# A change to a kernel

A Trainium2 kernel in raw Bass. Each change is traced through the code before it is run; then its result is given, and at the end why.

## The inputs

From the reference program:

~~~python
kernel_name = 'mk_conv_seq_d4_conv_nhwc768_r2_fec910'
~~~

The reference program's inputs, by name, type and shape:

~~~text
x: float32 [2, 64, 64, 384]
L0_conv_w1: float32 [2, 8, 48, 48]
L0_conv_b1: float32 [2, 8, 48]
L0_conv_w2: float32 [2, 8, 48, 48]
L0_conv_b2: float32 [2, 8, 48]
L1_conv_w1: float32 [2, 8, 48, 48]
L1_conv_b1: float32 [2, 8, 48]
L1_conv_w2: float32 [2, 8, 48, 48]
L1_conv_b2: float32 [2, 8, 48]
L2_conv_w1: float32 [8, 48, 48, 2]
L2_conv_b1: float32 [8, 48, 2]
L2_conv_w2: float32 [8, 48, 48, 2]
L2_conv_b2: float32 [8, 48, 2]
L3_conv_w1: float32 [2, 8, 48, 48]
L3_conv_b1: float32 [2, 8, 48]
L3_conv_w2: float32 [2, 8, 48, 48]
L3_conv_b2: float32 [2, 8, 48]
~~~

## The kernel

This version passes the check below. Parts that the changes do not touch are left out, as marked.

~~~python
import numpy as np
B, H, W, C = 2, 64, 64, 384
NB = 8
BS = C // NB
P = 128
NT = C // P
HP = H // 2
KW = W // 2 + 1
Q = 64
TOK = H * W
MODES = KW * H
BANK = 512
UNIT = 2 * BANK
UNITS = 4
HALF = 64
ROWS = HALF + BS
PAIRS = NB // 2
LAMBDA = 0.01
GROUPS = [7, 7, 7, 6, 6]
PASS_GROUPS = len(GROUPS)
PASSES = 2 * B
PASS_C = C // 2
PASS_PAIRS = PAIRS // 2
PASS_STEPS = PASS_GROUPS * PASS_PAIRS
PASS_ROWS = PASS_PAIRS * ROWS
STEPS = 2 * PASS_STEPS
ALL_STEPS = B * STEPS
ALL_GROUPS = PASSES * PASS_GROUPS
STEP_COLS = 2 * H * max(GROUPS)
ITEMS = 2 * PASS_GROUPS
X_PARTS = 4
X_HP = HP // X_PARTS
S1_UNITS = 2 * X_PARTS
FLIP_UNITS = 4
FLIP_HP = HP // FLIP_UNITS
FOLD = C // 2
FOLD_ROWS = FOLD // 2
Y_SLOTS = 3
STAGE_SLOTS, BM_SLOTS, D_SLOTS, TURN_SLOTS, AN_SLOTS = 3, 3, 2, 2, 2
# ... lines 40 to 42 left out
OUT_SLOTS = 4
PREP_OPERANDS, PREP_STEPS = 10, 18
PREP_ROUND = 10
A_ROUNDS, C_ROUNDS = ALL_STEPS + 6, ALL_STEPS + L3_LAG + 3
def step_of(s):
    m = s % STEPS
    q = m % PASS_STEPS // PASS_PAIRS
    return q, m // PASS_STEPS * PASS_PAIRS + m % PASS_PAIRS, sum(GROUPS[:q]), GROUPS[q]
def step_at(i, q, g):
    return i * STEPS + g // PASS_PAIRS * PASS_STEPS + q * PASS_PAIRS + g % PASS_PAIRS
def group_of(e):
    q = e % PASS_GROUPS
    return e // PASS_GROUPS, q, sum(GROUPS[:q]), GROUPS[q]
def columns_of(e):
    _, q, k0, nk = group_of(e)
    return (0, nk - 1) if q == 0 else (k0 - 1, k0 + nk - 1)
def bank_columns(e, part, half):
    c0, c1 = columns_of(e)
    lo, hi = ((0, 4), (4, c1 - c0))[part]
    mid = lo + (hi - lo + 1) // 2
    return ((lo, mid), (mid, hi))[half]
# ... lines 64 to 72 stand in the diff
        if r < ALL_STEPS:
            o += [("S2", r)]
        if 0 <= r - 4 < ALL_STEPS:
            o += [("TA", r - 4)]
        for p in range(1, PASSES):
            if 0 <= r - first_transform_round(p) < X_PARTS:
                o += [("S1", p, 2 * (r - first_transform_round(p)))]
        for p in range(PASSES - 1):
            if 0 <= r - flip_round(p) < FLIP_UNITS:
                o += [("6A", p, 0, r - flip_round(p))]
        if 0 <= r - 1 < ALL_STEPS:
            o += [("S3", r - 1)]
        if 0 <= r - 6 < 2 * ALL_GROUPS:
            o += [("5A", (r - 6) // 2, (r - 6) % 2)]
        if 0 <= r - 2 < ALL_STEPS:
            o += [("S4", r - 2)]
        for p in range(1, PASSES):
            if 0 <= r - first_transform_round(p) < X_PARTS:
                o += [("S1", p, 2 * (r - first_transform_round(p)) + 1)]
        for p in range(PASSES - 1):
            if 0 <= r - flip_round(p) < FLIP_UNITS:
                o += [("6A", p, 1, r - flip_round(p))]
        if r == PREP_ROUND:
            o += [("PR",)]
# ... lines 97 to 104 stand in the diff
            if 2 <= z + 1 < ITEMS:
                o += [("CF", z + 1, 0)]
            o += [("H2", z, 0)]
        if z >= 2:
            o += [("CI", z - 2, 0)]
        if z < ITEMS:
            o += [("H1", z, 2), ("H1", z, 3)]
            if 2 <= z + 1 < ITEMS:
                o += [("CF", z + 1, 1)]
        if z >= 2:
            o += [("CI", z - 2, 1)]
        if z < ITEMS:
            o += [("H2", z, 1)]
    for r in range(C_ROUNDS):
        if r < ALL_STEPS:
            o += [("3L2", r)]
        if 0 <= r - L3_LAG - 3 < 2 * ALL_GROUPS:
            o += [("5C", (r - L3_LAG - 3) // 2, (r - L3_LAG - 3) % 2)]
        if 0 <= r - L3_LAG < ALL_STEPS:
            o += [("3L3", r - L3_LAG)]
        if r < ALL_STEPS:
            o += [("4L2", r)]
        for p in range(PASSES - 1):
            if 0 <= r - last_inverse_round(p) < S1_UNITS:
                o += [("6C", p, r - last_inverse_round(p))]
        if 0 <= r - L3_LAG < ALL_STEPS:
            o += [("4L3", r - L3_LAG)]
        if 0 <= r - L3_LAG - 1 < ALL_STEPS:
            o += [("TC", r - L3_LAG - 1)]
    o += [("6C", PASSES - 2, v) for v in range(C_ROUNDS - last_inverse_round(PASSES - 2), S1_UNITS)]
    o += [("6C", PASSES - 1, v) for v in range(S1_UNITS)]
    return o
class Plan:
    VECTOR = {"PR", "TA"}
    SCALAR = {"S2", "S3", "H1", "3L2", "3L3", "TC"}
# ... lines 140 to 150 left out
def constants():
# ... lines 152 to 169 left out
    h = np.array([HP * j + X_HP // 2 * x + m for x in range(2 * X_PARTS) for j in range(2) for m in range(X_HP // 2)])
    none = np.zeros_like(re)
    def by_part(re, im):
        return np.stack([re[h].reshape(2 * X_PARTS, -1, 2 * H), im[h].reshape(2 * X_PARTS, -1, 2 * H)], 1).reshape(P, 2 * H)
# ... lines 174 to 176 left out
    for s in (sh, -sh):
        zr, zi = np.concatenate([ch, -s]), np.concatenate([s, ch])
        none = np.zeros_like(zr)
        inv.append([np.stack([a.reshape(P, 2, HP), b.reshape(P, 2, HP)], 2).reshape(P, P)
# ... lines 181 to 199 left out
    for m in range(2):
        for col in range(P):
            kc = BS * (2 * m + col // HALF) + col % HALF
            for part, of in enumerate((cos, sin)):
                w = 64 * of(n * kc, C)
                w[FOLD] *= 0.5
                for t in range(2):
                    rows = FOLD_ROWS + t
                    fwd_c[0:rows, t, part, m, col] = w[t * FOLD_ROWS:t * FOLD_ROWS + rows]
                if col % HALF <= BS:
                    inv_c[col, m, part] = of(n * kc, C) / (B * H * W * C / 32)
    parts = {"dft_w": dft_w, "identity": np.eye(P), "dft_h": dft_h, "inv_h": inv_h, "inv_h_flip": inv_h_flip,
             "inv_w": inv_w, "inv_w_flip": inv_w_flip}
    parts = {n: a.reshape(P, -1).astype(np.float32) for n, a in parts.items()}
    return parts, fwd_c.reshape(FOLD_ROWS + 1, -1).astype(np.float32), inv_c.reshape(P, -1).astype(np.float32)
STAGE_COLS = X_HP * PASS_ROWS
W3, W4 = 2 * PAIRS * ROWS, NB * 2 * HALF
FWD, INV, V3, V4 = 2 * 2 * 2 * P, 2 * 2 * (FOLD + 1), 2 * PAIRS * ROWS, NB * HALF
def build(nc, x, consts, fwd_c_dram, inv_c_dram, conv_w3, conv_w4, conv_bias, l1_w3, l1_bias, l1_q, l1_e, l1_t,
# ... lines 219 to 227 left out
    with ctx:
        def sb(name, n):
            return ctx.enter_context(nc.sbuf_tensor(name, [P, n], F32))
        def sem(name):
            return ctx.enter_context(nc.semaphore(name))
        def dram(name, shape):
            return nc.dram_tensor(name, shape, F32, kind="Internal").ap()
        spectrum = dram("spectrum", (B, C + 1, KW, 2, H))
        flipped = dram("flipped", (B, C, MODES))
        update = dram("update", (B, 2, FOLD + 1, MODES))
        rows_along_w = dram("rows_along_w", (PASSES, P, HP, PASS_ROWS))
        rows_along_h = dram("rows_along_h", (2 * PASSES, 4, HP, HP, PASS_C))
        first_mix = dram("first_mix", (P, V3))
        second_mix = dram("second_mix", (ROWS, V4))
        X_AT, STAGE_AT = 0, X_PARTS * X_HP * PASS_C
        BM_AT, BM_COLS = STAGE_AT + STAGE_SLOTS * STAGE_COLS, max(GROUPS) * PASS_ROWS
        TURN_COLS = max(GROUPS) * PASS_C
        G_COLS = HP * PASS_C
# ... lines 246 to 248 left out
        RG = sb("RG", 2 * G_COLS)
# ... lines 250 to 263 left out
        def X(k):
            at = X_AT + k * X_HP * PASS_C
            return RX[:, at:at + X_HP * PASS_C]
        def stage(p, k):
            at = STAGE_AT + (p * X_PARTS + k) % STAGE_SLOTS * STAGE_COLS
            return RX[:, at:at + STAGE_COLS]
        def Bm(e):
            at = BM_AT + e % BM_SLOTS * BM_COLS
            lo, hi = columns_of(e)
            return RX[:, at:at + (hi - lo) * PASS_ROWS].rearrange("p (k r) -> p k r", r=PASS_ROWS)
        def D(e):
            at = e % D_SLOTS * TURN_COLS
            return RD[:, at:at + GROUPS[e % PASS_GROUPS] * PASS_C].rearrange("p (k c) -> p k c", c=PASS_C)
        def turned(e):
            at = (D_SLOTS + e % TURN_SLOTS) * TURN_COLS
            lo, hi = columns_of(e)
# ... lines 280 to 301 left out
        OUT_COLS = X_HP * PASS_C
        def out_slot(p, k):
            at = (p * X_PARTS + k) % OUT_SLOTS * OUT_COLS
# ... lines 305 to 312 left out
        def y(m, side):
            n = 2 * 2 * H * GROUPS[m // 2]
            at = m % Y_SLOTS * 4 * STEP_COLS + side * n
# ... lines 316 to 330 left out
        assert Y_SLOTS * 4 * STEP_COLS <= BM_AT and b_at + 2 * PAIRS * N + 2 * N <= BM_AT + BM_SLOTS * BM_COLS
# ... lines 332 to 352 left out
        prep, prep_at, at = {}, {}, 0
        for name, n in (("va0", NB // 2 * BS), ("va1", NB // 2 * BS), ("vn0", NB // 2 * BS), ("vn1", NB // 2 * BS),
                        ("vas", NB // 2 * BS), ("vad", NB // 2 * BS), ("vns", NB // 2 * BS), ("vnd", NB // 2 * BS),
                        ("v", V3), ("q0", NB * ROWS), ("q1", NB * ROWS), ("q", NB * ROWS),
                        ("e0", NB * BS), ("e1", NB * BS), ("d", NB * BS), ("e", NB * BS),
                        ("t0", NB * BS), ("t1", NB * BS), ("w4", V4)):
            prep[name] = RG[:, at:at + n]
            prep_at[name] = at
            at += n
        assert at <= 2 * G_COLS
        psum = ctx.enter_context(nc.psum_tensor("psum", [P, UNITS * UNIT], F32))
        def unit(key):
            at = plan.unit[key] % UNITS * UNIT
            return psum[:, at:at + UNIT]
        def banks(key):
            return unit(key).rearrange("p (a n) -> p a n", a=2)
        filled = sem("filled")
        vec_emptied = sem("vec_emptied")
        act_emptied = sem("act_emptied")
        dft_w_loaded = sem("dft_w_loaded")
        consts_loaded = sem("consts_loaded")
        lambda_set = sem("lambda_set")
# ... lines 375 to 380 stand in the diff
        prep_loaded = sem("prep_loaded")
        prep_zeroed = sem("prep_zeroed")
        prep_step = sem("prep_step")
        prep_stored = sem("prep_stored")
        conv_loaded = [sem(f"conv_loaded{n}") for n in range(3)]
        conv_signed = sem("conv_signed")
        fwd_loaded = sem("fwd_loaded")
        mix_loaded = sem("mix_loaded")
        folded = sem("folded")
        updated = sem("updated")
        modes_stored = [sem(f"modes_stored{s}") for s in range(A_SLOTS)]
        flipped_stored = [sem(f"flipped_stored{s}") for s in range(AN_SLOTS)]
        zero_stored = sem("zero_stored")
        zero_set = sem("zero_set")
        y_loaded = [sem(f"y_loaded{s}") for s in range(Y_SLOTS)]
        y_summed = sem("y_summed")
        y_joined = sem("y_joined")
        an_loaded = [[sem(f"an_loaded{b}{half}") for half in range(2)] for b in range(2)]
        s_folded = sem("s_folded")
        s_joined = sem("s_joined")
        result_stored = [sem(f"result_stored{b}") for b in range(B)]
        modes_loaded = [sem(f"modes_loaded{s}") for s in range(C_SLOTS)]
        update_loaded = [sem(f"update_loaded{s}") for s in range(R_SLOTS)]
        out_stored = [sem(f"out_stored{s}") for s in range(OUT_SLOTS)]
        def wait_filled(eng, key):
            eng.wait_ge(filled, plan.unit[key] + 1)
        def wait_emptied(eng, key):
            if key in plan.vec:
                eng.wait_ge(vec_emptied, plan.vec[key])
            if key in plan.act:
                eng.wait_ge(act_emptied, plan.act[key])
        def wait_modes_stored(eng, s):
            eng.wait_ge(modes_stored[s % A_SLOTS], 32 * (s // A_SLOTS + 1))
        def wait_last_modes_stored(eng):
            for s in range(ALL_STEPS - A_SLOTS, ALL_STEPS):
# ... lines 416 to 428 stand in the diff
        def spectrum_rows(b):
            c0 = b * BS + (b >= NB // 2)
            return slice(c0, c0 + BS)
        def updates_a(s):
            return s + 1
        def c_updates():
            counts, k = {}, ALL_STEPS
            for r in range(ALL_STEPS + L3_LAG):
                if r == 0:
                    for s in (0, 1):
                        k += 1
                        counts["J", s] = k
                if r + 2 < ALL_STEPS:
                    k += 1
                    counts["J", r + 2] = k
                if r < ALL_STEPS:
                    k += 1
                    counts["L2", r] = k
                if r >= L3_LAG:
                    k += 1
                    counts["L3", r - L3_LAG] = k
            return counts
        c_count = c_updates()
        def wait_updated_c(eng, *key):
# ... lines 453 to 458 stand in the diff
            first, n_first = const_at["dft_w"]
            assert first == 0
# ... lines 461 to 478 stand in the diff
            def store_turned(e):
                lo, hi = columns_of(e)
                for x in range(4):
                    sp.dma_start(rows_along_h[group_of(e)[0], x, lo:hi].rearrange("k h c -> h k c"),
                                 turned(e)[x * HP:(x + 1) * HP]).then_inc(turned_stored[e % TURN_SLOTS], 16)
            def wait_g_free(p):
                if p == 0:
                    sp.wait_ge(prep_stored, 32)
                elif p in (2, 3):
                    wait_filled(sp, ("6A", p - 2, PASS_PAIRS - 1, FLIP_UNITS - 1))
                elif p in (4, 5):
                    wait_filled(sp, ("CI", ITEMS - 1, 1))
                elif p in (6, 7):
                    wait_filled(sp, ("6C", p - 6, S1_UNITS - 1))
            def load_g(p):
                wait_g_free(p)
                wait_turned_stored(sp, PASS_GROUPS * (p + 1) - 2)
                wait_turned_stored(sp, PASS_GROUPS * (p + 1) - 1)
# ... lines 497 to 508 stand in the diff
            for k in range(X_PARTS):
                load_x(0, k)
            sp.dma_start(const[:, n_first:], consts[:, n_first:]).then_inc(consts_loaded, 16)
            sp.dma_start(RW[:, 0:W3], conv_w3[0]).then_inc(conv_loaded[0], 16)
            sp.dma_start(RW[0:ROWS, W3:W3 + W4], conv_w4[0]).then_inc(conv_loaded[0], 16)
            sp.dma_start(RW[0:ROWS, W3 + W4:], conv_bias[0]).then_inc(conv_loaded[0], 16)
            sp.dma_start(l1_bias_sb, l1_bias).then_inc(conv_loaded[0], 16)
            def load_prep(name, src):
                parts, n_rows, cols = src.shape
                dst = RG[0:n_rows, prep_at[name]:prep_at[name] + parts * cols]
                sp.dma_start(dst.rearrange("p (a c) -> p a c", c=cols), src.rearrange("a p c -> p a c")
                             ).then_inc(prep_loaded, 16)
            def load_y(m):
                q, i = m // 2, m % 2
                if m >= Y_SLOTS:
                    sp.wait_ge(y_joined, 2 * B * ((m - Y_SLOTS) // 2 + 1))
                for g in range(PAIRS):
                    wait_modes_stored(sp, step_at(i, q, g))
                nk, k0 = GROUPS[q], sum(GROUPS[:q])
                loaded = y_loaded[m % Y_SLOTS]
                for side in range(2):
                    src = spectrum[i, side * FOLD:(side + 1) * FOLD, k0:k0 + nk].rearrange("(t p) k a h -> p t (k a h)", t=2)
                    dst = y(m, side)[0:FOLD_ROWS].rearrange("p t k a h -> p t (k a h)")
                    sp.dma_start(dst, src).then_inc(loaded, 16)
                n = nk * 2 * H
                last = spectrum[i, C:C + 1, k0:k0 + nk].rearrange("c k a h -> c (k a h)")
                at = m % Y_SLOTS * 4 * STEP_COLS
                for part in range(4):
                    sp.dma_start(RX[FOLD_ROWS:FOLD_ROWS + 1, at + part * n:at + (part + 1) * n], last).then_inc(loaded, 16)
            def load_an(z):
                q, b = z // 2, z % 2
                n0, n = sum(GROUPS[:q]) * H, GROUPS[q] * H
                src = flipped[b].rearrange("(g s c) n -> s c g n", s=2, c=BS)
                for half in range(2):
                    g = slice(half * PASS_PAIRS, (half + 1) * PASS_PAIRS)
                    for s in range(2):
                        sp.dma_start(an[b][s * HALF:s * HALF + BS, g, 0:n], src[s, :, g, n0:n0 + n]
                                     ).then_inc(an_loaded[b][half], 16)
            def load_conv(n):
                a = conv_at[n]
                sp.dma_start(a[:, 0:W3], conv_w3[n]).then_inc(conv_loaded[n], 16)
# ... lines 550 to 556 stand in the diff
                load_x(1, k)
            load_prep("q0", l1_q)
            load_prep("e0", l1_e)
            load_prep("t0", l1_t)
# ... lines 561 to 572 stand in the diff
                    load_bm(e)
                if r % 2 == 1 and 0 <= (r - 7) // 2 < ALL_GROUPS:
                    e = (r - 7) // 2
# ... lines 576 to 590 stand in the diff
                    sp.dma_start(v4[0:ROWS], second_mix).then_inc(mix_loaded, 16)
                    sp.dma_start(inv_c, inv_c_dram).then_inc(mix_loaded, 16)
# ... lines 593 to 602 stand in the diff
            load_an(1)
            load_conv(2)
            for z in range(ITEMS - 2):
                wait_filled(sp, ("H1", z, PAIRS - 1))
                load_an(z + 2)
                if z + 4 < ITEMS:
                    load_y(z + 4)
            def load_step(s):
                q, g, k0, nk = step_of(s)
                i = s // STEPS
                if s >= C_SLOTS:
                    wait_filled(sp, ("TC", s - C_SLOTS))
                dst = modes_c(s).rearrange("p (k a h) -> p k a h", a=2, h=H)
                for b in range(2):
                    sp.dma_start(dst[b * HALF:b * HALF + BS], spectrum[i, spectrum_rows(2 * g + b), k0:k0 + nk]
                                 ).then_inc(modes_loaded[s % C_SLOTS], 16)
                if s >= R_SLOTS:
                    wait_updated_c(sp, "J", s - R_SLOTS)
                sp.wait_ge(result_stored[i], 48 * (q + 1))
                dst = update_c(s).rearrange("p (a n) -> p a n", a=2)
                n0, cols = k0 * H, nk * H
                for b in range(2):
                    upper = g // 2
                    c0 = (2 * g + b) * BS - upper * (FOLD - 1)
                    rows = slice(b * HALF, b * HALF + BS)
                    for a in range(2):
                        sp.dma_start(dst[rows, a], update[i, a ^ upper, c0:c0 + BS, n0:n0 + cols]
                                     ).then_inc(update_loaded[s % R_SLOTS], 16)
            sp.wait_ge(y_joined, 2 * ITEMS)
            for r in range(-5, C_ROUNDS):
                if r + 5 < ALL_STEPS:
                    load_step(r + 5)
                e = (r - L3_LAG - 4) // 2
                if r % 2 == 0 and 0 <= e < ALL_GROUPS:
                    for part in range(2):
                        wait_emptied(sp, ("5C", e, part))
                    store_turned(ALL_GROUPS + e)
# ... lines 640 to 646 stand in the diff
        def _(pool):
            def store_an(p, g):
                wait_emptied(pool, ("6A", p, g, FLIP_UNITS - 1))
                c0 = p % 2 * PASS_C + g * (PASS_C // 2)
                pool.dma_start(flipped[p // 2, c0:c0 + PASS_C // 2], AN(p, g)
                               ).then_inc(flipped_stored[(p * PASS_PAIRS + g) % AN_SLOTS], 16)
            for m in range(STAGE_SLOTS):
                at = STAGE_AT + m * STAGE_COLS
                pad = RX[:, at:at + STAGE_COLS].rearrange("p (m r) -> p m r", r=ROWS)[:, :, BS:HALF]
                nc.gpsimd.memset(pad, 0.0).then_inc(pads_zeroed, 1)
            zeros = RN[0:KW, 0:2 * H]
            nc.gpsimd.memset(zeros, 0.0).then_inc(zero_set, 1)
# ... lines 659 to 664 stand in the diff
                s = r - 3
                if 0 <= s < ALL_STEPS:
                    i, (q, g, k0, nk) = s // STEPS, step_of(s)
                    stored = modes_stored[s % A_SLOTS]
                    src = modes_a(s).rearrange("p (k a h) -> p k a h", a=2, h=H)
                    pool.wait_ge(updated, updates_a(s))
                    for b in range(2):
                        pool.dma_start(spectrum[i, spectrum_rows(2 * g + b), k0:k0 + nk], src[b * HALF:b * HALF + BS]
                                       ).then_inc(stored, 16)
                if r == PREP_ROUND + 1:
                    pool.wait_ge(prep_step, PREP_STEPS)
                    pool.dma_start(first_mix, prep["v"]).then_inc(prep_stored, 16)
                    pool.dma_start(second_mix, prep["w4"][0:ROWS]).then_inc(prep_stored, 16)
                for p in range(PASSES - 1):
                    if r == flip_round(p) + FLIP_UNITS:
                        for g in range(PASS_PAIRS):
                            store_an(p, g)
            for g in range(PASS_PAIRS):
                store_an(PASSES - 1, g)
            for z in range(ITEMS):
                q, b = z // 2, z % 2
                n0, n = sum(GROUPS[:q]) * H, GROUPS[q] * H
                for t in range(2):
                    wait_emptied(pool, ("CI", z, t))
                for sign in range(2):
                    dst = update[b, sign, 0:FOLD, n0:n0 + n].rearrange("(t p) n -> p t n", t=2)
                    pool.dma_start(dst, result[b][0:FOLD_ROWS, :, sign, 0:n]).then_inc(result_stored[b], 16)
                last = update[b, :, FOLD:FOLD + 1, n0:n0 + n].rearrange("s c n -> c s n")
                pool.dma_start(last, result[b][FOLD_ROWS:FOLD_ROWS + 1, 1, :, 0:n]).then_inc(result_stored[b], 16)
            for p in range(PASSES):
                for k in range(X_PARTS):
                    wait_emptied(pool, ("6C", p, 2 * k))
                    wait_emptied(pool, ("6C", p, 2 * k + 1))
                    pool.dma_start(out[p, k], out_slot(p, k)).then_inc(out_stored[(p * X_PARTS + k) % OUT_SLOTS], 16)
            for s in range(OUT_SLOTS):
                pool.wait_ge(out_stored[s], 16 * (PASSES * X_PARTS // OUT_SLOTS))
        @block.tensor
        def _(pe):
# ... lines 703 to 707 left out
            def s1(p, v):
                key, k = ("S1", p, v), v // 2
# ... lines 710 to 713 left out
                for to in range(2):
                    at = (to * X_HP // 2 + v % 2 * 2) * PASS_C
# ... lines 716 to 741 left out
            def mix_first(key, layer, n, src):
# ... lines 743 to 745 left out
                for a in range(2):
                    for b in range(2):
                        rows = slice(b * HALF, b * HALF + BS)
                        dst = bank[0:ROWS, b * BANK:b * BANK + nk * H].rearrange("p (k h) -> p k h", h=H)
                        mm = nc.tensor.matmul(dst, w3[layer][rows, a, g], src[rows, :, a], start=a == 0, stop=a == 1)
# ... lines 751 to 762 left out
            def turn(key, n, src):
# ... lines 764 to 769 left out
            def s5(key, matrix, stage, first):
                _, e, part = key
                if part == 0:
# ... lines 773 to 775 left out
                for half in range(2):
                    lo, hi = bank_columns(e, part, half)
                    dst = bank[:, half * BANK:half * BANK + (hi - lo) * PASS_C].rearrange("p (k c) -> p k c", c=PASS_C)
                    d = D(first + e)
                    if e % PASS_GROUPS == 0 and lo == 0:
                        nc.tensor.matmul(dst[:, 0], matrix[:, P:2 * P], d[:, 0], start=True, stop=False)
                        nc.tensor.matmul(dst[:, 0], matrix[:, 2 * P:3 * P], d[:, 1], start=False, stop=True)
                        mm = nc.tensor.matmul(dst[:, 1:], matrix[:, 0:P], d[:, 2:hi + 1], start=True, stop=True)
                    else:
                        at = lo + (e % PASS_GROUPS == 0)
                        mm = nc.tensor.matmul(dst, matrix[:, 0:P], d[:, at:at + hi - lo], start=True, stop=True)
# ... lines 787 to 798 left out
            def s6c(key):
                _, p, v = key
                if v == 0:
                    pe.wait_ge(g_loaded[p % 2], g_uses(PASSES + p))
                bank = take(key)
                n, k = 2 * PASS_C, v // 2
                for to in range(2):
                    h = k * X_HP + to * X_HP // 2 + v % 2 * 2
                    for j in range(2):
                        rows = slice(j * HALF, (j + 1) * HALF)
                        dst = bank[to * HALF:(to + 1) * HALF, j * BANK:j * BANK + n].rearrange("p (h c) -> p h c", c=PASS_C)
                        mm = nc.tensor.matmul(dst, inv_w[rows], G(p)[rows, h:h + 2], start=True, stop=True)
                mm.then_inc(filled, 1)
            def cf(z, m):
# ... lines 813 to 816 left out
                for part in range(2):
                    for t in range(2):
                        rows = slice(0, FOLD_ROWS + t)
                        mm = nc.tensor.matmul(bank[:, part * BANK:part * BANK + n], fwd_c_view[rows, t, part, m],
                                              uv[d][rows, part, t, 0:n], start=t == 0, stop=t == 1)
                mm.then_inc(filled, 1)
            def h1(z, g):
                key, q, b = ("H1", z, g), z // 2, z % 2
# ... lines 825 to 837 left out
            def h2(z, h):
                key, q = ("H2", z, h), z // 2
                n = GROUPS[q] * H
                wait_emptied(pe, ("H1", z, 2 * h + 1))
# ... lines 842 to 848 left out
            def ci(z, h):
# ... lines 850 to 854 left out
                for part in range(2):
                    for g in range(2):
                        mm = nc.tensor.matmul(bank[0:FOLD_ROWS + h, part * BANK:part * BANK + n],
                                              inv_c_view[:, g, part, cols], s_sum[b][:, part, g, 0:n],
# ... lines 859 to 861 left out
            for key in plan.order:
                stage = key[0]
                if stage == "S1":
# ... lines 865 to 878 left out
                elif stage == "TA":
                    _, s = key
                    pe.wait_ge(updated, updates_a(s))
                    turn(key, s, modes_a(s))
                elif stage == "5A":
                    s5(key, cst("inv_h_flip"), "TA", 0)
                elif stage == "6A":
# ... lines 886 to 890 left out
                elif stage == "H1":
                    h1(*key[1:])
                elif stage == "H2":
# ... lines 894 to 912 left out
                elif stage == "TC":
                    _, s = key
                    wait_updated_c(pe, "L3", s)
                    turn(key, s, modes_c(s))
                elif stage == "5C":
                    s5(key, cst("inv_h"), "TC", ALL_GROUPS)
                elif stage == "6C":
                    s6c(key)
        def s1_views(key, j):
            _, p, v = key
            n = 2 * PASS_ROWS
            at = j * (STAGE_COLS // 2) + v % 2 * n
            dst = stage(p, v // 2)[:, at:at + n].rearrange("p (m r) -> p m r", r=ROWS)
            dst = bass.AP(dst.tensor, dst.offset, [list(dst.ap[0]), [ROWS, n // ROWS], [HALF, 2], [1, BS]])
            return dst, banks(key)[:, j, 0:2 * PASS_C].rearrange("p (m b c) -> p m b c", b=2, c=BS)
        def turn_views(key, first):
# ... lines 929 to 932 left out
            dst = D(first + s // PASS_PAIRS)[:, :, c0:c0 + 2 * BS].rearrange("p k (b c) -> p k b c", b=2)
            return dst, src
        def s5_views(key, half, first):
            _, e, part = key
            lo, hi = bank_columns(e, part, half)
            src = banks(key)[:, half, 0:(hi - lo) * PASS_C].rearrange("p (k c) -> p k c", c=PASS_C)
            return turned(first + e)[:, lo:hi], src
        def s6a_views(key, half):
# ... lines 941 to 943 left out
            dst = AN(p, g).rearrange("p (w j h) -> p h j w", j=2, h=HP)[:, h0:h0 + n]
            return dst, banks(key)[0:PASS_C // 2, half, 0:n * 2 * KW].rearrange("p (h j w) -> p h j w", j=2, w=KW)
# ... lines 946 to 950 left out
        def o_views(key, n, slot):
            nk = step_of(n)[3]
            dst = shrunk(slot, nk)[0:ROWS].rearrange("p (a n) -> p a n", a=2)
            return dst, banks(key)[0:ROWS, :, 0:nk * H]
        def wait_stage_free(eng, key):
            _, p, v = key
            if p == 0 and v == 0:
                eng.wait_ge(pads_zeroed, STAGE_SLOTS)
            m = p * X_PARTS + v // 2 - STAGE_SLOTS
            if v % 2 == 0 and m >= 0:
                wait_stage_stored(eng, m // X_PARTS, m % X_PARTS)
        def wait_turn_free(eng, e):
            if e >= TURN_SLOTS:
                wait_turned_stored(eng, e - TURN_SLOTS)
        def wait_an_free(eng, key):
            _, p, g, v = key
            if p == 0 and v == 0:
                eng.wait_ge(zero_stored, 16 * B)
            if p > 0 and v == 0:
                wait_flipped_stored(eng, p - 1, g)
        def wait_out_free(eng, key):
            _, p, v = key
            if p == 0 and v == 0:
                for b in range(B):
                    eng.wait_ge(result_stored[b], 48 * PASS_GROUPS)
            m = p * X_PARTS + v // 2 - OUT_SLOTS
            if v % 2 == 0 and m >= 0:
                eng.wait_ge(out_stored[m % OUT_SLOTS], 16 * (m // OUT_SLOTS + 1))
        @block.scalar
        def _(act):
            def copy(dst, src):
                return nc.scalar.activation(dst, src, ACT.Copy)
# ... lines 983 to 991 left out
            def above(key, n, slot):
                dst, src = o_views(key, n, slot)
                wait_filled(act, key)
                nc.scalar.activation(dst, src, ACT.Relu, bias=minus_lambda_l0 if key[0] == "S4" else minus_lambda
                                     ).then_inc(act_emptied, 1)
            act.wait_ge(lambda_set, 2)
            for key in plan.order:
# ... lines 999 to 1001 left out
                if stage == "S1":
# ... lines 1003 to 1022 left out
                elif stage in ("5A", "5C"):
                    at = 0 if stage == "5A" else ALL_GROUPS
# ... lines 1025 to 1027 left out
                elif stage == "6A":
# ... lines 1029 to 1038 left out
                elif stage == "H1":
# ... lines 1040 to 1046 left out
                elif stage == "H2":
                    _, z, h = key
                    n = GROUPS[z // 2] * H
                    dst = shrunk(h, GROUPS[z // 2]).rearrange("p (a n) -> p a n", a=2)
                    if z > 0:
                        act.wait_ge(vec_emptied, plan.vec["H2", z - 1, h])
                    wait_filled(act, key)
                    nc.scalar.activation(dst, banks(key)[:, :, 0:n], ACT.Relu, bias=minus_lambda_l1
                                         ).then_inc(act_emptied, 1)
                elif stage == "CI":
# ... lines 1057 to 1061 left out
                    elif h == 0:
                        for g in range(PASS_PAIRS):
                            wait_flipped_stored(act, PASSES - 1, g)
# ... lines 1065 to 1080 left out
                elif stage == "TC":
                    _, s = key
                    e = s // PASS_PAIRS
                    if s == 0:
                        for b in range(B):
                            act.wait_ge(result_stored[b], 48 * PASS_GROUPS)
# ... lines 1087 to 1089 left out
                    copy(*turn_views(key, ALL_GROUPS)).then_inc(act_emptied, 1)
# ... lines 1091 to 1095 left out
        def _(vec):
            def copy(dst, src):
                return nc.vector.tensor_copy(dst, src)
# ... lines 1099 to 1111 left out
            def add_to(modes, s, src, edges, edge_scale):
# ... lines 1113 to 1119 left out
                last = nc.vector.tensor_tensor(m[:, :, k], m[:, :, k], src[:, :, k], ALU.add)
                if edges:
                    vec.wait_ge(folded, folds_done)
                    for a in range(2):
                        z = folds[0:ROWS, a * edges * H:(a + 1) * edges * H].rearrange("p (k h) -> p k h", h=H)
                        last = nc.vector.scalar_tensor_tensor(out=m[:, a, 0:edges], in0=z, scalar=edge_scale,
# ... lines 1126 to 1129 left out
                last.then_inc(updated, 1)
            def shrink(key, n, slot):
                dst, src = o_views(key, n, slot)
                vec.wait_ge(act_emptied, plan.act[key])
                nc.vector.scalar_tensor_tensor(out=dst, in0=src, scalar=LAMBDA / 64 if key[0] == "S4" else LAMBDA, in1=dst, op0=ALU.add, op1=ALU.min
# ... lines 1135 to 1167 left out
            def halve_v():
# ... lines 1169 to 1171 left out
                for s, lo, part in ((0, 0, vas), (0, HALF, vad), (1, 0, vnd), (1, HALF, vns)):
                    step(nc.vector.tensor_scalar(v[:, s, :, lo:lo + BS], part, 0.5, None, ALU.mult))
# ... lines 1174 to 1189 left out
            def sign(layer):
                vec.wait_ge(conv_loaded[layer], 64 if layer == 0 else 48)
                part = w3[layer][:, 1, :, 0:BS]
                nc.vector.tensor_scalar(part, part, -1.0, None, ALU.mult).then_inc(conv_signed, 1)
# ... lines 1194 to 1197 left out
                part = w4[layer][HALF:ROWS, :, :, 0]
                nc.vector.tensor_scalar(part, part, -1.0, None, ALU.mult).then_inc(conv_signed, 1)
            def sum_sides(m):
                vec.wait_ge(y_loaded[m % Y_SLOTS], 96 * (m // Y_SLOTS + 1))
# ... lines 1202 to 1208 left out
            def join_images(z):
                q, d = z // 2, z % 2
                vec.wait_ge(y_summed, 8 * (q + 1))
                for f in range(2):
                    dst = uv[d][0:FOLD_ROWS + 1, f, :, 0:GROUPS[q] * H].rearrange("p t (k h) -> p t k h", h=H)
                    nc.vector.tensor_tensor(dst, plane(2 * q, 1, f), plane(2 * q + 1, 1, f), (ALU.add, ALU.subtract)[d]
                                            ).then_inc(y_joined, 1)
            def fold_s(z):
                vec.wait_ge(vec_emptied, plan.vec["H2", z, 1])
# ... lines 1218 to 1221 left out
            def join_s(q):
                vec.wait_ge(s_folded, 2 * B * (q + 1))
# ... lines 1224 to 1230 left out
            for key in plan.order:
# ... lines 1232 to 1234 left out
                if stage == "S1":
# ... lines 1236 to 1238 left out
                    if key == ("S1", 0, S1_UNITS - 1):
# ... lines 1240 to 1242 left out
                elif stage == "S4":
                    _, s = key
                    shrink(key, s, s % 2)
                    vec.wait_ge(vec_emptied, plan.vec[key])
                    add_to(modes_a(s), s, shrunk(s % 2, step_of(s)[3]), edges_of(s), 0.5)
                    if s == 2:
                        prepare_q()
                    elif s == 3:
                        prepare_e()
                    elif s == 4:
                        halve_q()
                    elif s == 5:
                        finish_e()
                    elif s == 6:
                        halve_v()
                    elif s == 7:
                        halve_t()
                elif stage == "TA":
                    _, s = key
                    e = s // PASS_PAIRS
                    if e >= D_SLOTS:
# ... lines 1264 to 1273 stand in the diff
                        join_images(0)
                    elif s == ALL_STEPS - 1:
                        join_images(1)
                elif stage in ("5A", "5C"):
                    at = 0 if stage == "5A" else ALL_GROUPS
                    wait_turn_free(vec, at + key[1])
                    wait_filled(vec, key)
                    copy(*s5_views(key, 1, at)).then_inc(vec_emptied, 1)
                elif stage == "6A":
                    wait_an_free(vec, key)
                    wait_filled(vec, key)
                    copy(*s6a_views(key, 1)).then_inc(vec_emptied, 1)
                    if key == ("6A", PASSES - 1, 0, 1):
                        sum_sides(2)
                        sum_planes(2)
                    elif key == ("6A", PASSES - 1, 1, 1):
                        sum_sides(3)
                        sum_planes(3)
                    elif key == ("6A", PASSES - 1, 1, 3):
                        join_images(2)
                elif stage == "CF":
# ... lines 1295 to 1301 left out
                    if h == 0 and 1 < z < ITEMS - 1:
                        if z % 2 == 0:
                            join_images(z + 1)
                        elif z + 2 < ITEMS:
                            sum_sides(z + 2)
                elif stage == "H2":
# ... lines 1308 to 1325 left out
                    if z > 0 and h == 0 and z + 3 < ITEMS:
# ... lines 1327 to 1332 left out
                elif stage == "CI":
# ... lines 1334 to 1339 left out
                    if z == 0 and h == 0:
                        for e in (ALL_GROUPS - 2, ALL_GROUPS - 1):
# ... lines 1342 to 1347 left out
                    if h == 0 and z % 2 == 0 and z + 4 < ITEMS:
                        join_images(z + 4)
                    elif h == 0 and z % 2 == 1 and z + 5 < ITEMS:
                        sum_planes(z + 5)
                elif stage == "4L2":
# ... lines 1353 to 1357 left out
                    if s + 2 < ALL_STEPS:
# ... lines 1359 to 1373 left out
    at = places().reshape(NB, BS)
# ... lines 1375 to 1418 left out
def kernel(x, **weights):
# ... lines 1420 to 1428 left out
    parts, fwd_c, inv_c = constants()
    const_at, at = {}, 0
    for name, a in parts.items():
        const_at[name] = (at, a.shape[1])
        at += a.shape[1]
    arrays = {
        "x": np.asarray(x)[..., places()].reshape(B, 2, X_PARTS, X_HP, W, 2, PASS_C).transpose(0, 5, 2, 1, 4, 3, 6)
        .reshape(PASSES, X_PARTS, P, X_HP * PASS_C),
        "consts": np.concatenate(list(parts.values()), 1),
# ... lines 1438 to 1451 left out
    out = nc.dram_tensor("out", (PASSES, X_PARTS, P, X_HP * PASS_C), mybir.dt.float32, kind="ExternalOutput").ap()
    build(nc, *ins, out, const_at)
    r = run_bass_kernel_spmd(nc, [arrays], core_ids=[0])
    y = r.results[0]["out"].reshape(B, 2, X_PARTS, 2, W, 2, X_HP // 2, PASS_C)
    y = y.transpose(0, 5, 2, 3, 6, 4, 1, 7).reshape(B, H, W, C)
# ... lines 1457 to 1459 left out
~~~

## The check

Each version is built for the chip and then run in the instruction-level simulator with its race detector on. The run must end, and the outputs must be finite and agree with the reference within bounds. A version can fail by a data race, a semaphore race, a deadlock, NaN or inf, wrong values, a read of memory that it has not written, or a refusal by the build. The simulator fills memory that was never written with NaN and refuses most reads of bytes that still belong to an earlier tile.

## Change 1, to the kernel above

~~~diff
--- before.py
+++ after.py
@@ -64,9 +64,9 @@
 def first_transform_round(p):
     return 3 if p == 1 else 10 * p - 8
 def flip_round(p):
-    return 10 * p + 18
+    return 10 * p + (18 if p == PASSES - 2 else 19)
 def last_inverse_round(p):
-    return 10 * p + (16 if p < PASSES - 2 else 18)
+    return 10 * p + (16 if p < PASSES - 2 else 21)
 def order():
     o = [("S1", 0, v) for v in range(S1_UNITS)]
     for r in range(A_ROUNDS):
@@ -97,8 +97,10 @@
         if 0 <= r - ALL_STEPS - 4 < 2:
             o += [("CF", 0, r - ALL_STEPS - 4)]
     o += [("CF", 1, h) for h in range(2)]
+    for h in range(2):
+        o += [("H1", 0, 2 * h), ("H1", 0, 2 * h + 1), ("H2", 0, h)]
     o += [("6A", PASSES - 1, g, v) for g in range(PASS_PAIRS) for v in range(FLIP_UNITS)]
-    for z in range(ITEMS + 2):
+    for z in range(1, ITEMS + 2):
         if z < ITEMS:
             o += [("H1", z, 0), ("H1", z, 1)]
         if z < ITEMS:
@@ -375,6 +377,7 @@
         pads_zeroed = sem("pads_zeroed")
         x_loaded = [sem(f"x_loaded{k}") for k in range(X_PARTS)]
         stage_stored = [sem(f"stage_stored{s}") for s in range(STAGE_SLOTS)]
+        first_stage_stored = [sem(f"first_stage_stored{k}") for k in range(X_PARTS)]
         bm_loaded = [sem(f"bm_loaded{s}") for s in range(BM_SLOTS)]
         turned_stored = [sem(f"turned_stored{s}") for s in range(TURN_SLOTS)]
         g_loaded = [sem(f"g_loaded{s}") for s in range(2)]
@@ -416,13 +419,16 @@
                 wait_modes_stored(eng, s)
         def wait_stage_stored(eng, p, k):
             m = p * X_PARTS + k
-            eng.wait_ge(stage_stored[m % STAGE_SLOTS], 64 * (m // STAGE_SLOTS + 1))
+            halves = sum(n % STAGE_SLOTS == m % STAGE_SLOTS for n in range(min(m + 1, X_PARTS)))
+            eng.wait_ge(stage_stored[m % STAGE_SLOTS], 64 * (m // STAGE_SLOTS + 1) - 32 * halves)
+            if p == 0:
+                eng.wait_ge(first_stage_stored[k], 32)
         def wait_bm_loaded(eng, e):
             eng.wait_ge(bm_loaded[e % BM_SLOTS], 16 * (e // BM_SLOTS + 1))
         def wait_turned_stored(eng, e):
             eng.wait_ge(turned_stored[e % TURN_SLOTS], 64 * (e // TURN_SLOTS + 1))
         def g_uses(p):
-            return sum(16 * (8 if m % PASSES == PASSES - 1 else 1) for m in range(p % 2, p + 1, 2))
+            return sum(16 * (8 if m == 2 * PASSES - 1 else 1) for m in range(p % 2, p + 1, 2))
         def wait_flipped_stored(eng, p, g):
             m = p * PASS_PAIRS + g
             eng.wait_ge(flipped_stored[m % AN_SLOTS], 16 * (m // AN_SLOTS + 1))
@@ -453,6 +459,10 @@
             eng.wait_ge(updated, c_count[key])
         def edges_of(s):
             return 2 if step_of(s)[0] == 0 else 0
+        def stage_views(p, k, x):
+            at = (4 * k + x) * X_HP
+            return (rows_along_w[p, at:at + X_HP].rearrange("y q r -> q y r"),
+                    stage(p, k)[x * HP:(x + 1) * HP].rearrange("q (y r) -> q y r", r=PASS_ROWS))
         block = ctx.enter_context(nc.Block())
         @block.sync
         def _(sp):
@@ -461,18 +471,16 @@
             sp.dma_start(const[:, 0:n_first], consts[:, 0:n_first]).then_inc(dft_w_loaded, 16)
             def load_x(p, k):
                 sp.dma_start(X(k), x[p, k]).then_inc(x_loaded[k], 16)
-            def store_stage(p, k):
+            def store_stage(p, k, parts):
                 wait_emptied(sp, ("S1", p, 2 * k))
                 wait_emptied(sp, ("S1", p, 2 * k + 1))
-                for x in range(4):
-                    at = (4 * k + x) * X_HP
-                    sp.dma_start(rows_along_w[p, at:at + X_HP].rearrange("y q r -> q y r"),
-                                 stage(p, k)[x * HP:(x + 1) * HP].rearrange("q (y r) -> q y r", r=PASS_ROWS)
-                                 ).then_inc(stage_stored[(p * X_PARTS + k) % STAGE_SLOTS], 16)
+                for x in range(parts):
+                    dst, src = stage_views(p, k, x)
+                    sp.dma_start(dst, src).then_inc(stage_stored[(p * X_PARTS + k) % STAGE_SLOTS], 16)
             def load_bm(e):
                 p, q, _, _ = group_of(e)
                 if q == 0:
-                    for k in range(1, X_PARTS):
+                    for k in range(X_PARTS):
                         wait_stage_stored(sp, p, k)
                 lo, hi = columns_of(e)
                 sp.dma_start(Bm(e), rows_along_w[p, :, lo:hi]).then_inc(bm_loaded[e % BM_SLOTS], 16)
@@ -497,12 +505,12 @@
                 src = rows_along_h[p].rearrange("x k h c -> (x k) h c")
                 sp.dma_start(G(p), src).then_inc(g_loaded[p % 2], 16)
             def load_g_part(p, last):
-                e = PASS_GROUPS * (p + 1) - 2 + last
+                e = PASS_GROUPS * (p + 1) - (2 if last else 4)
                 if not last:
                     wait_g_free(p)
-                    wait_turned_stored(sp, e - 1)
-                wait_turned_stored(sp, e)
-                split = columns_of(PASS_GROUPS * (p + 1) - 1)[0]
+                for turn in (e, e + 1):
+                    wait_turned_stored(sp, turn)
+                split = columns_of(PASS_GROUPS * (p + 1) - 2)[0]
                 lo, hi = (split, HP) if last else (0, split)
                 for x in range(4):
                     sp.dma_start(G(p)[x * HP + lo:x * HP + hi], rows_along_h[p, x, lo:hi]).then_inc(g_loaded[p % 2], 16)
@@ -550,7 +558,7 @@
                 sp.dma_start(a[0:ROWS, W3:W3 + W4], conv_w4[n]).then_inc(conv_loaded[n], 16)
                 sp.dma_start(a[0:ROWS, W3 + W4:], conv_bias[n]).then_inc(conv_loaded[n], 16)
             for k in range(X_PARTS):
-                store_stage(0, k)
+                store_stage(0, k, 2)
             for e in range(BM_SLOTS):
                 load_bm(e)
             for k in range(X_PARTS):
@@ -561,12 +569,6 @@
             load_prep("va0", l1_w3)
             sp.dma_start(fwd_c, fwd_c_dram).then_inc(fwd_loaded, 16)
             for r in range(A_ROUNDS):
-                for p in range(1, PASSES):
-                    k = r - first_transform_round(p)
-                    if 0 <= k < X_PARTS:
-                        store_stage(p, k)
-                        if p + 1 < PASSES:
-                            load_x(p + 1, k)
                 e = (r + 4) // 2
                 if r % 2 == 0 and BM_SLOTS <= e < ALL_GROUPS:
                     wait_filled(sp, ("S2", 2 * (e - BM_SLOTS) + 1))
@@ -576,15 +578,21 @@
                     for part in range(2):
                         wait_emptied(sp, ("5A", e, part))
                     store_turned(e)
-                for p in range(PASSES):
-                    if p < PASSES - 1 and r == 10 * p + 16:
+                for p in range(1, PASSES):
+                    k = r - first_transform_round(p)
+                    if 0 <= k < X_PARTS:
+                        store_stage(p, k, 4)
+                        if p + 1 < PASSES:
+                            load_x(p + 1, k)
+                for p in range(PASSES - 1):
+                    if r == 10 * p + 16:
                         load_g(p)
-                    elif p == PASSES - 1 and r == 10 * p + 14:
-                        load_g_part(p, 0)
-                if r == 37:
+                if r == 36:
                     sp.wait_ge(zero_stored, 16 * B)
-                    for m in range(Y_SLOTS):
+                    for m in range(B):
                         load_y(m)
+                if r == 38:
+                    load_y(B)
                 if r == 41:
                     wait_filled(sp, ("6A", 2, PASS_PAIRS - 1, FLIP_UNITS - 1))
                     sp.dma_start(v3, first_mix).then_inc(mix_loaded, 16)
@@ -593,10 +601,10 @@
                     for g in range(PASS_PAIRS):
                         wait_flipped_stored(sp, 1, g)
                     load_an(0)
+            load_g(PASSES - 1)
+            load_y(3)
             wait_filled(sp, ("S4", ALL_STEPS - 1))
             load_conv(1)
-            load_g_part(PASSES - 1, 1)
-            load_y(3)
             wait_filled(sp, ("6A", PASSES - 1, PASS_PAIRS - 1, FLIP_UNITS - 1))
             for g in range(PASS_PAIRS):
                 wait_flipped_stored(sp, PASSES - 1, g)
@@ -640,7 +648,7 @@
                 for p in range(PASSES):
                     if p < PASSES - 1 and r == 10 * p + 15:
                         load_g(PASSES + p)
-                    elif p == PASSES - 1 and r == 10 * p + 13:
+                    elif p == PASSES - 1 and r == 10 * p + 11:
                         load_g_part(PASSES + p, 0)
             load_g_part(2 * PASSES - 1, 1)
         @block.gpsimd
@@ -659,6 +667,12 @@
             pool.wait_ge(zero_set, 1)
             for i in range(B):
                 pool.dma_start(spectrum[i, FOLD].rearrange("k a h -> k (a h)"), zeros).then_inc(zero_stored, 16)
+            for k in range(X_PARTS):
+                wait_emptied(pool, ("S1", 0, 2 * k))
+                wait_emptied(pool, ("S1", 0, 2 * k + 1))
+                for x in range(2, 4):
+                    dst, src = stage_views(0, k, x)
+                    pool.dma_start(dst, src).then_inc(first_stage_stored[k], 16)
             nc.gpsimd.memset(prep["w4"][0:ROWS], 0.0).then_inc(prep_zeroed, 1)
             nc.gpsimd.memset(prep["v"], 0.0).then_inc(prep_zeroed, 1)
             for r in range(A_ROUNDS):
@@ -1264,10 +1278,10 @@
                         wait_filled(vec, ("5A", e - D_SLOTS, 1))
                     wait_filled(vec, key)
                     copy(*turn_views(key, 0)).then_inc(vec_emptied, 1)
-                    if s == ALL_STEPS - 6:
+                    if s == ALL_STEPS - 5:
                         sum_sides(0)
                         sum_planes(0)
-                    elif s == ALL_STEPS - 5:
+                    elif s == ALL_STEPS - 4:
                         sum_sides(1)
                         sum_planes(1)
                     elif s == ALL_STEPS - 2:
~~~

### Trace

1. The diff, hunk by hunk.
 - (a) `flip_round` becomes 10p+19 for p = 0, 1 and stays 38 for p = 2. `last_inverse_round(2)` goes from 38 to 41. `first_transform_round` is context and does not change.
 - (b) `order()`: H1 and H2 of item 0 move before the last 6A, and the z loop starts at 1.
 - (c) New semaphores `first_stage_stored[0..3]`.
 - (d) `wait_stage_stored` subtracts 32 per half-counted store and adds a wait for p = 0. `g_uses` counts 8 DMAs only for m = 7.
 - (e) A new helper `stage_views`.
 - (f) `store_stage` takes `parts`, and `load_bm` waits k = 0..3 instead of 1..3.
 - (g) `load_g_part` uses other groups and another split.
 - (h) The pass-0 SP stores cover two of four parts.
 - (i) In the SP round loop the `store_stage` block moves from the top to after `store_turned`. `load_g` is simplified, and `load_y` moves to rounds 36 and 38.
 - (j) `load_g(3)` and `load_y(3)` come after the loop.
 - (k) The `load_g_part` round for pass 7 is 10p+11.
 - (l) Pool stores parts 2 and 3 of pass 0.
 - (m) The vector engine's `sum_sides(0)` and `sum_sides(1)` come one TA step later.

2. Hunk (b): is any key lost or doubled? Old z = 0 gave H1 0..3, H2 0 and 1, no CF (2 <= 1 is false) and no CI. The new lines give H1(0,0), H1(0,1), H2(0,0), H1(0,2), H1(0,3), H2(0,1). The loop from z = 1 still emits CF(2) at z = 1 and CI(0) at z = 2. No key is lost. The change for `last_inverse_round(2)` = 41 is complemented by the tail range starting at `C_ROUNDS - last_inverse_round(PASSES - 2)`, so all eight units of 6C pass 2 appear once, provided that start is between 0 and 8; L3_LAG is on a line left out.

3. Hunks (c), (d), (h), (l): do the counts agree? Stage number m = 4p+k uses slot m % 3.
 - Slot 0 takes m = 0 (32 from SP), m = 3 (32), m = 6 (64). The waits are 64-32 = 32, 128-64 = 64, 192-64 = 128. The running sums are 32, 64, 128.
 - Slot 1 takes m = 1 (32), m = 4 (64), m = 7 (64). The waits are 32, 96, 160, equal to the sums.
 - Slot 2 takes m = 2 (32) and m = 5 (64), with waits 32 and 96.
 - `first_stage_stored[k]` gets 2 x 16 = 32, as the wait wants.

 Could m = 3's increments meet the wait for m = 0? Its store follows the evacuation of S1(0,6), whose first writer runs `wait_stage_free` for m = 0. The increments are ordered. The counts close.

4. Hunk (l): does Pool's new source exist? Pool waits both `wait_emptied` keys of S1(0, 2k) and S1(0, 2k+1) before reading partitions 64..127 of the stage. The pads were memset by Pool earlier, and S1's evacuation waits `pads_zeroed`. Rows of `rows_along_w` for x = 2, 3 differ from SP's x = 0, 1, so the writes are disjoint. The DMA goes from SBUF to DRAM with the same shape as before, so it is legal. The prep memsets come later on Pool but raise the same `prep_zeroed`.

5. Hunks (f) and (i): `load_bm(e)` for the first group of a pass waits for all four stores of that pass. Is every such store issued earlier on SP? Pass 0: `store_stage(0, k, 2)` for all k precedes `load_bm(0)`. Closed.

 For p >= 1 the store for part k is in round `first_transform_round(p) + k`. `load_bm(5p)` is in the even round r with (r+4)//2 = 5p, thus r = 10p-4.
 - p = 2: stores in rounds 12..15, load in round 16. In order.
 - p = 3: stores in 22..25, load in 26. In order.
 - p = 1: `return 3 if p == 1` gives rounds 3, 4, 5, 6, while the load is in round 6.

6. Round 6 traced with the new order. e = (6+4)//2 = 5, r is even and 3 <= 5 < 20, so SP runs `wait_filled(sp, ("S2", 2 * (e - BM_SLOTS) + 1))` = S2 step 5, then `load_bm(5)`. `group_of(5)` gives p = 1, q = 0. The waits run k = 0, 1, 2, 3.
 - k = 3 means m = 7, slot 1: `64 * (7 // 3 + 1) - 32 * 1` = 160.
 - The increments on `stage_stored[1]` issued so far are m = 1 with 32 and m = 4 with 64, total 96. m = 7 is the only other source up to there.
 - `store_stage(1, 3, 4)` is in the block `k = r - first_transform_round(p)` with r = 6, k = 3, and that block now stands after `store_turned(e)`, below `load_bm(e)` in the same iteration.

 SP waits for 160 and would issue the DMAs that bring it to 160 only after that wait. Before the change the block stood at the top of the iteration, so the store came first.

7. Could another queue supply the missing 64? Pool's new loop covers pass 0 only and increments `first_stage_stored`, not `stage_stored`. All printed increments of `stage_stored` come from `store_stage`, which SP alone calls. Could an over-count from slot 1 reach 160? The next user of slot 1 is m = 10, pass 2, also on SP in a later round. The wait cannot be met.

 Could the guard skip the wait? `if q == 0` holds for e = 5, and `range(X_PARTS)` includes 3 (as did the old range). The Trainium skill's raw Bass model has a sequencer's semaphore wait hold that sequencer, and its DMA page says any DMA wait happens on the issuing sequencer before dispatch, so later SP DMAs do not overtake it.

8. Does anything stop earlier? Rounds 0, 2 and 4 call e = 2 (below BM_SLOTS), 3 and 4, with q = 3 and 4, so they carry no stage waits. Rounds 3, 4 and 5 issue `store_stage(1, 0..2)`, whose sources S1(1, 0..5) come from PE rounds 3..5 and need only slots freed by pass 0 and X parts loaded before. Those complete. SP thus reaches round 6.

9. The remaining places, briefly.
 - `g_uses(3)` = 16+16 = 32 matches `load_g(3)` with one DMA, and `g_uses(7)` = 16+16+16+128 matches eight DMAs.
 - `load_g_part(7, 0)` waits turns 36 and 37, and the split is the start of group 38's columns. The last part waits 38 and 39. Covered.
 - `load_y(2)` in round 38 needs q = 1 modes of image 0, steps up to 13, stored long before.
 - `load_y(3)` needs `y_joined` of 4 from `join_images(0)` and `join_images(1)`, both of which come with TA steps at the end of the A rounds.

 None of these is met before round 6.

10. Weighing: the reordered SP loop makes `load_bm(5)` wait in round 6 for a store that the same queue issues after it. This does not depend on timing. Group 5's Bm is never loaded, pass 1's S2 steps starve, and the run does not end. The semaphore arithmetic itself is sound, and no earlier race was found. The forecast is a deadlock.

Verdict before the run: it deadlocks (chance of passing: 3 in 100).

### Result

The version deadlocked.

~~~text
DeadlockException: Deadlock detected!
simulate(): machine quiescent with 37 timeline(s) still parked — deadlock:
  core 0 I-1196: parked on SemWait { wait: SyncWait { sync_type: semaphore, id: 136, ant_name: Some("updated"), wait_mode: sem_ge_imm, wait_value: Some(9), wait_reg: None }, receive_overhead_ns: 8 }
  core 0 I-142: parked on SemWait { wait: SyncWait { sync_type: semaphore, id: 112, ant_name: Some("stage_stored1"), wait_mode: sem_ge_imm, wait_value: Some(160), wait_reg: None }, receive_overhead_ns: 0 }
  core 0 I-1844: parked on SemWait { wait: SyncWait { sync_type: semaphore, id: 120, ant_name: Some("bm_loaded2"), wait_mode: sem_ge_imm, wait_value: Some(32), wait_reg: None }, receive_overhead_ns: 29 }
  core 0 I-6046: parked on SemWait { wait: SyncWait { sync_type: semaphore, id: 100, ant_name: Some("filled"), wait_mode: sem_ge_imm, wait_value: Some(54), wait_reg: None }, receive_overhead_ns: 8 }
[cut]
~~~

## Trying a fix

Step 6 found this fault, and step 7 excludes another supplier. I-142 is parked on `stage_stored1` for 160, the wait for part 3 of pass 1 in `load_bm(5)`. `bm_loaded2` at 32 is group 5's missing load. The message is cut.

~~~diff
--- before.py
+++ after.py
@@ -570,8 +570,4 @@
             sp.dma_start(fwd_c, fwd_c_dram).then_inc(fwd_loaded, 16)
             for r in range(A_ROUNDS):
-                e = (r + 4) // 2
-                if r % 2 == 0 and BM_SLOTS <= e < ALL_GROUPS:
-                    wait_filled(sp, ("S2", 2 * (e - BM_SLOTS) + 1))
-                    load_bm(e)
                 if r % 2 == 1 and 0 <= (r - 7) // 2 < ALL_GROUPS:
                     e = (r - 7) // 2
@@ -585,4 +581,8 @@
                         if p + 1 < PASSES:
                             load_x(p + 1, k)
+                e = (r + 4) // 2
+                if r % 2 == 0 and BM_SLOTS <= e < ALL_GROUPS:
+                    wait_filled(sp, ("S2", 2 * (e - BM_SLOTS) + 1))
+                    load_bm(e)
                 for p in range(PASSES - 1):
                     if r == 10 * p + 16:
~~~

In round 6 `store_stage(1, 3, 4)` now precedes `load_bm(5)`, so 96 + 64 = 160 arrives. Turned stores fall in odd rounds and Bm loads in even ones, so the stage stores keep their new place after `store_turned`. No count or buffer changes. The remaining risk is a fault hidden behind the deadlock, chiefly in the earlier H1 and H2 of item 0, whose buffers are mostly on left-out lines. Chance of passing: 82 in 100.

The patched version passed the check.

The run confirms that `load_bm(5)` below the stores ends the deadlock and that no second fault showed behind it in the simulator; the patched version was not run on a chip. The patch cures the fault. It gives up only the Bm load's place ahead of the stage stores in even rounds. Putting the store block back at the top would also mend it, at the price of its new place after `store_turned`.

## Why change 1 failed

The deciding rule comes from the code, with the Trainium skill's DMA page: a DMA's semaphore wait happens on the issuing sequencer before dispatch, so a queue must issue a store before it waits for it.

The old loop waited for `k` = 3 too; the store block at the top of the round protected it. A chip would hang as well (not run).

The trace in hindsight. Steps 5 to 7 decided it: the load and the store it waits for share a round, and nobody but SP raises `stage_stored`. The slot sums of step 3, the `g_uses` totals and the turns 36 to 39 of step 9 recount. Step 2 left the 6C tail depending on `L3_LAG`, on a left-out line; the patched version keeps that order, so this doubt closes for the simulator. It also keeps the Pool stores and the half counts of steps 3 and 4.

To carry over. When blocks are reordered inside one queue's round loop, list for each wait the round in which its increments are issued. Where a store and the load waiting for it fall in the same round on the same queue, the store must stand first.
